# A change to a kernel

A Trainium2 kernel in raw Bass. Each change is traced through the code before it is run; then its result is given, and at the end why.

## The inputs

The reference program's inputs, by name, type and shape:

~~~text
x: float32 [8, 128, 256]
ctx_2048: float32 [8, 128, 256]
g_xattn: float32 [2]
g_ffn: float32 [2]
L0_xattn_ln_w: float32 [256]
L0_xattn_ln_b: float32 [256]
L0_xattn_wq: float32 [2048, 256]
L0_xattn_wq_scale: float32 []
L0_xattn_q_in_scale: float32 [256]
L0_xattn_wqx: float32 [2048, 256]
L0_xattn_wqx_scale: float32 []
L0_xattn_qx_in_scale: float32 [256]
L0_xattn_wk: float32 [1024, 256]
L0_xattn_wk_scale: float32 []
L0_xattn_k_in_scale: float32 [256]
L0_xattn_wv: float32 [1024, 256]
L0_xattn_wv_scale: float32 []
L0_xattn_v_in_scale: float32 [256]
L0_xattn_w_kv_x: float32 [2048, 256]
L0_xattn_qln_w: float32 [128]
L0_xattn_qln_b: float32 [128]
L0_xattn_kln_w: float32 [128]
L0_xattn_kln_b: float32 [128]
L0_xattn_qxln_w: float32 [128]
L0_xattn_qxln_b: float32 [128]
L0_xattn_kxln_w: float32 [128]
L0_xattn_kxln_b: float32 [128]
L0_xattn_wproj: float32 [256, 4096]
L0_xattn_proj_w_scale: float32 []
L0_xattn_proj_in_scale: float32 []
L0_xattn_proj_smooth: float32 [4096]
L0_ffn_Wg: float32 [8, 256]
L0_ffn_W1: float32 [8, 176, 256]
L0_ffn_W2: float32 [8, 176, 256]
L0_ffn_W3: float32 [8, 256, 176]
L1_xattn_WQ: float32 [128, 128]
L1_xattn_WK: float32 [128, 128]
L1_xattn_WV: float32 [128, 128]
L1_ffn_gate_weight: float32 [8, 256]
L1_ffn_wi: float32 [8, 256, 1024]
L1_ffn_wo: float32 [8, 1024, 256]
~~~

## The kernel

This version passes the check below. Parts that the changes do not touch are left out, as marked.

~~~python
import concourse.bass as bass
from concourse import mybir
from contextlib import ExitStack
F32 = mybir.dt.float32
F32R = mybir.dt.float32r
BF16 = mybir.dt.bfloat16
U16 = mybir.dt.uint16
U32 = mybir.dt.uint32
ALU = mybir.AluOpType
ACT = mybir.ActivationFunctionType
AX = mybir.AxisListType
P = 128
NB, DM = 8, 256
KD = DM // P
G, DH = 8, 128
EPS = 1e-5
CONSTS = (-0.5, EPS, 0.5, 1.0 / DH, 0.25, 0.5, 1.0 / DM, 0.25)
FP8_MAX = 448.0
PARAM_COLS = dict(ln_w=KD, ln_b=KD, in_scale=4 * KD, w_scale=4, q_w=1, q_b=1, k_w=1, k_b=1,
                  qx_w=1, qx_b=1, kx_w=1, kx_b=1, smooth=4 * G, g_xattn=2, g_ffn=2, proj_in=1, proj_w=1)
NPARAM = sum(PARAM_COLS.values())
E0, H0 = 8, 176
HID = E0 * H0
NJ = HID // P
TB = 512
NBLK, TPB = NB * P // TB, TB // P
E1, I1, CAP = 8, 1024, 160
NI = I1 // P
HALF = CAP // 2
TABLE_COLS = dict(mask=3 * P, iota_e=E1, tri=P)
NTABLE = sum(TABLE_COLS.values())
def flamingo(nc, x_in, ctxT_in, params_in, wqkv_in, wkvx_in, wproj_in, ident_in, w12_in, w3_in, wg_in, sel_in,
             table_in, ctx_in, wqkv1_in, gw_in, wiwo_in, out):
    es = ExitStack()
    with es:
        sems = {}
        def sem(name):
            return es.enter_context(nc.semaphore(name))
        def wait(eng, s, value):
            if isinstance(value, int) and value <= 0:
                return
            eng.wait_ge(s, value)
        top = [(nc.sbuf_base + 63) // 64 * 64]
        def place(name, shape, dt, at=None):
            size = 1
            for n in shape[1:]:
                size *= n
            size = (size * (2 if dt in (BF16, U16) else 4) + 31) // 32 * 32
            if at is None:
                at = top[0]
                top[0] += size
            return nc.alloc_sbuf_tensor_at(name, list(shape), dt, offset=at)
        X = place("X", [P, NB, DM], F32)
        ctx_at = top[0]
        CTXT = place("CTXT", [P, NB, KD, P], F32)
# ... lines 56 to 61 left out
        def param(name, j=None, n=1):
            a, b = col[name]
            return prm[:, a:b] if j is None else prm[:, a + j:a + j + n]
# ... lines 65 to 69 left out
        WH = place("WH", [P, G, KD, 768], F32R)
        WL = place("WL", [P, G, KD, 768], F32R)
        WX = place("WX", [P, G, KD, 256], F32)
        region1_end = slot_wp = top[0]
        WP = place("WP", [P, G, 4, DM], BF16)
# ... lines 75 to 77 left out
        QT = place("QT", [P, 2, 4, P], F32)
        KT = place("KT", [P, 2, 2, P], F32)
        V = place("V", [P, G, 2, DH], F32)
        prob = place("prob", [P, 2, 4, P], F32)
        PT = place("PT", [P, 2, 4, P], F32)
        stage = place("stage", [P, 3, 768], F32)
        XQ = place("XQ", [P, 4, KD, P], F32R)
        CT = place("CT", [P, KD, P], F32)
# ... lines 86 to 91 left out
        CAT = place("CAT", [P, 2, 4, P], BF16)
# ... lines 93 to 105 left out
        PS = es.enter_context(nc.psum_tensor("PS", [P, 8, 512], F32))
# ... lines 107 to 109 left out
        def over(name, shape, dt=F32):
            nonlocal at
            size = 1
            for n in shape[1:]:
                size *= n
            t = place(name, shape, dt, at=at)
            at += (size * (2 if dt in (BF16, U16) else 4) + 31) // 32 * 32
            return t
# ... lines 118 to 125 left out
        SLOT = 4 * (KD * I1 + NI * DM)
# ... lines 127 to 130 left out
        WI = [place(f"WI{e}", [P, KD, I1], F32, at=slots[e]) for e in range(E1)]
        WO = [place(f"WO{e}", [P, NI, DM], F32, at=slots[e] + 4 * KD * I1) for e in range(E1)]
        at = slot_rest + SLOT
        N = over("N", [P, NB, DM])
        NT = over("NT", [P, KD, NB * P])
        table = over("table", [P, NTABLE])
        tcol, n = {}, 0
# ... lines 138 to 140 left out
        WG = over("WG", [P, KD, E0])
        GW = over("GW", [P, KD, E1])
# ... lines 143 to 145 left out
        zeros = over("zeros", [P, DM])
# ... lines 147 to 154 left out
        tri = over("tri", [P, P], BF16)
        ones = over("ones", [P, P], BF16)
# ... lines 157 to 160 left out
        NTH = place("NTH", [P, KD, NB * P], F32R, at=slot_rest)
        NTL = place("NTL", [P, KD, NB * P], F32R, at=slot_rest + 4 * KD * NB * P)
        WTE = over("WTE", [16, NB * P], F32R)
        SEL = over("SEL", [16, HID], F32R)
        selraw_at = at
        sA = over("sA", [P, 2, TB])
        tB = over("tB", [P, 2, TB])
        HHH = over("HHH", [P, 2, TB], F32R)
        HHL = over("HHL", [P, 2, TB], F32R)
# ... lines 170 to 173 left out
        CTX = place("CTX", [P, NB, DM], F32, at=ctx_at)
        at = work_at
        assert 2 * KD * NB * P <= KD * I1 + NI * DM
        QK = over("QK", [P, 2, 2, DM])
        VT = over("VT", [P, 2, 2, P])
# ... lines 179 to 184 left out
        DT = over("DT", [P, 2, KD, CAP])
        ET = over("ET", [P, 2, KD, CAP])
        HM = over("HM", [P, NI, CAP])
        DIN = over("DIN", [P, E1, 2, DM])
        EO = place("EO", [HALF, 2, 2, DM], F32, at=ctx_at)
        assert at <= nc.sbuf_usable_end, at
        GR = place("GR", [P, NB, DM], F32, at=region2)
        ein = nc.dram_tensor("ein", [E1 * CAP, DM], F32, kind="Internal").ap()
        eout = nc.dram_tensor("eout", [E1 * CAP, DM], F32, kind="Internal").ap()
# ... lines 194 to 213 left out
        MARKS = ("sums", "diff", "d2", "scaled", "var", "eps", "rstd")
        h_marks, ln_marks = [[sem(f"{kind}_{m}") for m in MARKS] for kind in ("heads", "ln")]
        hstd, ln_rstd = h_marks[-1], ln_marks[-1]
        MEAN, RSTD = 4, 8
        norm5_done, nbias_done, negative_done = sem("norm5_done"), sem("nbias_done"), sem("negative_done")
        LATER = 2 * NB
# ... lines 220 to 224 left out
        Z = {n: sem(n) for n in names}
# ... lines 226 to 234 left out
        LAG_NORM, LAG_T, LAG_S, LAG_EXP, LAG_PT, LAG_O, LAG_ROUND, LAG_F = 1, 2, 3, 4, 5, 6, 7, 8
        def schedule(eng, step):
            for g in range(G):
                step(0, g, 0)
            with eng.Fori(1, NB - 1) as b:
                for g in range(G):
                    step(b, g, 1)
            for g in range(G):
                step(NB - 1, g, 2)
            for g in range(LAG_F):
                step(NB, g, 3)
        def unit(b, g, lag, kind):
            if kind == 0 and g < lag or kind == 3 and g >= lag:
                return None
            ub = b if g >= lag else b - 1
            return G * b + (g - lag), (g - lag) % G, ub
        LAG_SC, LAG_SM, LAG_VT, LAG_PV, LAG_N3, LAG_G3 = 1, 2, 3, 4, 5, 6
        def schedule1(step):
            for n in range(NB + LAG_G3):
                step(n, lambda lag, n=n: n - lag if 0 <= n - lag < NB else None)
        EARLY = NB - 1
        PARTS = [range(EARLY), range(EARLY, NB), range(TPB), range(TPB, NB)] + [range(b, b + 1) for b in range(NB)]
        BANKS = ((0, 3), (3, 3), (6, 2))
# ... lines 258 to 260 left out
        def _(sp):
# ... lines 262 to 277 left out
            def expert_weights(e):
                sp.dma_start(WI[e][:, :, :], wiwo_in[e, :, 0:KD * I1].rearrange("p (k i) -> p k i", k=KD))\
                    .then_inc(wiwo_in_s[e], 16)
                sp.dma_start(WO[e][:, :, :], wiwo_in[e, :, KD * I1:].rearrange("p (c o) -> p c o", c=NI))\
                    .then_inc(wiwo_in_s[e], 16)
# ... lines 283 to 286 left out
            sp.wait_ge(P_done, NB * G)
            sp.dma_start(WG[:, :, :], wg_in).then_inc(Z["wg_in_s"], 16)
            sp.dma_start(table[:, :], table_in).then_inc(Z["table_in_s"], 16)
            sp.dma_start(GW[:, :, :], gw_in).then_inc(Z["gw_in_s"], 16)
# ... lines 291 to 296 left out
            expert_weights(2)
            sp.wait_ge(Z["zeroed"], 1)
            for e in range(E1):
                for h in range(2):
                    at = CAP * e + HALF * h
                    sp.dma_start(ein[at:at + HALF], zeros[0:HALF, :]).then_inc(ein_zero, 16)
            sp.wait_ge(Z["w12h"], NJ)
            sp.wait_ge(Z["w12l"], NJ)
            expert_weights(3)
            sp.wait_ge(Z["y_done"], NBLK * NJ)
            for e in (0, 4, 5, 6):
                expert_weights(e)
# ... lines 309 to 323 left out
        def _(pool):
# ... lines 325 to 328 left out
            def mean_rstd(u, rows, stats, n, kind, ready, marks, negative=None, ready_at=None):
# ... lines 330 to 332 left out
                pool.wait_ge(ready, ready_at or u + 1)
                tt(rows(3, 1), stats(1, 1), stats(4, 1), ALU.subtract).then_inc(hdiff, 1)
                tt(rows(0, 2), stats(1, 2), stats(4, 2), ALU.add).then_inc(hsums, 1)
                pool.wait_ge(hdiff, u + 1)
                tt(rows(2, 1), rows(3, 1), rows(3, 1), ALU.mult).then_inc(hd2, 1)
                pool.wait_ge(hsums, u + 1)
                pool.wait_ge(hd2, u + 1)
                tt(rows(4, 3), rows(0, 3), const(2 + 3 * kind, 3), ALU.mult).then_inc(hscaled, 1)
                if negative is not None:
                    tt(negative, rows(0, 1)[:, 0, n - 1:n], consts[:, 0, 0:1], ALU.mult).then_inc(negative_done, 1)
                pool.wait_ge(hscaled, u + 1)
                tt(rows(7, 1), rows(5, 1), rows(6, 1), ALU.add).then_inc(hvar, 1)
                pool.wait_ge(hvar, u + 1)
                tt(rows(9, 1), rows(7, 1), const(1, 1), ALU.add).then_inc(heps, 1)
                pool.wait_ge(heps, u + 1)
                tt(rows(8, 1), rows(9, 1), const(0, 1), ALU.pow).then_inc(hrstd, 1)
            def heads(u, r):
                wait(pool, norm_done, u - 1)
                wait(pool, norm5_done, u - 1)
                mean_rstd(u, lambda i, m: sm[:, r, i:i + m], lambda i, m: st[:, r, :, i:i + m]
                          .rearrange("p n f -> p f n"), 6, 0, stats_done, h_marks, negative=nbias[:, r, 0:1])
                pool.wait_ge(hstd, u + 1)
                pool.wait_ge(negative_done, u + 1)
                nc.gpsimd.tensor_tensor(nbias[:, r, 1:2], nbias[:, r, 0:1], sm[:, r, RSTD, 5:6], ALU.mult)\
                    .then_inc(nbias_done, 1)
            def batch_rstd(c, j):
                mean_rstd(2 * c + j, lambda i, m: lsm[:, j, i:i + m].unsqueeze(2),
                          lambda i, m: lst[:, j, i:i + m].unsqueeze(2), 1, 1, ln_stats, ln_marks)
            def part_rstd(u):
                t0, t1 = PARTS[u][0], PARTS[u][-1] + 1
                mean_rstd(LATER + u, lambda i, m: sm8[:, i:i + m, t0:t1], lambda i, m: st8[:, t0:t1, i:i + m]
                          .rearrange("p n f -> p f n"), t1 - t0, 1, st_done, ln_marks,
                          ready_at=u + 1)
            batch_rstd(0, 0)
            batch_rstd(0, 1)
            def step(b, g, kind):
                if kind == 0 and g < 4:
                    nc.gpsimd.dma_start(WP[:, 2 * g:2 * g + 2], wproj_in[:, 2 * g:2 * g + 2]).then_inc(wp_in[g], 16)
                at = unit(b, g, LAG_NORM, kind)
                if at:
                    heads(at[0], at[1] % 2)
                if kind < 2 and g < 2:
                    batch_rstd(b + 1, g)
                if kind == 3 and g == 0:
                    part_rstd(0)
# ... lines 378 to 402 left out
        def _(act):
# ... lines 404 to 407 left out
            def split_high(n):
                g, k = divmod(n, KD)
                act.wait_ge(stage_in[n % 3], 16 * (n // 3 + 1))
                for t, (a, b) in enumerate(((0, 256), (256, 384), (384, 512), (512, 768))):
                    last = nc.scalar.activation(WH[:, g, k, a:b], stage[:, n % 3, a:b], ACT.Identity,
                                                scale=wsc[:, t * KD + k:t * KD + k + 1])
                last.then_inc(wh_done, 1)
            def evacuate_projection(u, g):
                wait(act, norm_done, u - 1)
                wait(act, norm5_done, u - 1)
                wait(act, O_done, u - 6)
                act.wait_ge(P_done, u + 1)
                nc.scalar.activation(raw[:, g % 2], pP[:, :, 0:384], ACT.Identity)
                nc.scalar.activation(V[:, g], pP[:, :, 384:512], ACT.Identity).then_inc(evP_done, 1)
            def exponentials(u, g):
                wait(act, PT_done, u - 1)
                act.wait_ge(max_done, u + 1)
                for j in range(4):
                    last = nc.scalar.activation(prob[:, g % 2, j], pS[:, j], ACT.Exp, bias=nmax[:, g % 2, j:j + 1],
                                                accum_out=psum_[:, g % 2, j:j + 1])
                last.then_inc(exp_done, 1)
            def evacuate_queries(u, g):
                wait(act, S_done, u - 1)
                act.wait_ge(T_done, u + 1)
                for j in range(2):
                    last = nc.scalar.activation(QT[:, g % 2, 2 * j:2 * j + 2].rearrange("p j s -> p (j s)"),
                                                pTq[:, 256 * j:256 * j + 256], ACT.Identity,
                                                scale=qaff[:, 2 * j:2 * j + 1], bias=qaff[:, 2 * j + 1:2 * j + 2])
                last.then_inc(evTq_done, 1)
            def evacuate_keys(u, g):
                wait(act, S_done, u - 1)
                for j, name in enumerate(("k", "kx")):
                    last = nc.scalar.activation(KT[:, g % 2, j], pTk[:, P * j:P * j + P], ACT.Identity,
                                                scale=param(name + "_w"), bias=param(name + "_b"))
                last.then_inc(evTk_done, 1)
            def normalise_last(u, g):
                wait(act, T_done, u - 1)
                act.wait_ge(nbias_done, u + 1)
                nc.scalar.activation(nrm[:, g % 2, 5], raw[:, g % 2, 1, 2 * DH:3 * DH], ACT.Identity,
                                     scale=sm[:, g % 2, RSTD, 5:6], bias=nbias[:, g % 2, 1:2]).then_inc(norm5_done, 1)
            def prep_lnT(c):
                wait(act, qi_y, c)
                for k in range(KD):
                    last = nc.scalar.activation(lnT[:, k], pTk[:, 256 + P * k:256 + P * k + P], ACT.Identity,
                                                scale=param("ln_w", k), bias=param("ln_b", k))
                last.then_inc(lnT_done, 1)
            def out_scale(u, g):
                wait(act, cat_done, u - 1)
                act.wait_ge(O_done, u + 1)
                for j in range(4):
                    last = nc.scalar.activation(cy[:, g % 2, P * j:P * j + P], pO[:, j], ACT.Identity,
                                                scale=rsm[:, 4 * g + j:4 * g + j + 1])
                last.then_inc(co_y, 1)
            def evacuate_probs(u, g):
                wait(act, O_done, u - 1)
                act.wait_ge(PT_done, u + 1)
                nc.scalar.activation(PT[:, g % 2], pPT[:, :, :], ACT.Identity).then_inc(evPT_done, 1)
            def tokens_transposed(u, dst, done):
                act.wait_ge(Z["n_T"], u + 1)
                for t0, t1 in ((0, TPB), (TPB, EARLY)) if u == 0 else ((EARLY, NB),):
                    src = PS[:, t0 // TPB:t0 // TPB + 3:2, P * (t0 % TPB):P * (t0 % TPB + t1 - t0)]
                    last = nc.scalar.activation(dst[:, :, P * t0:P * t1], src, ACT.Identity)
                last.then_inc(done, 1)
            def split_w12_high(j):
                c = slice(P * j, P * j + P)
                nc.scalar.activation(W12H[:, :, :, c], W12[:, :, :, c], ACT.Identity).then_inc(Z["w12h"], 1)
            def split_w3_high(j):
                nc.scalar.activation(W3H[:, j], W3[:, j], ACT.Identity).then_inc(Z["w3h"], 1)
            for n in range(KD):
# ... lines 477 to 481 left out
            def step(b, g, kind):
                if kind == 0 and g + 1 < G:
                    for k in range(KD):
                        split_high((g + 1) * KD + k)
# ... lines 486 to 494 left out
                if t:
                    evacuate_queries(t[0], t[1])
                    if kind < 2 and g == 3:
                        prep_lnT(b + 1)
                    evacuate_keys(t[0], t[1])
                hd = unit(b, g, LAG_NORM, kind)
                if hd:
                    normalise_last(hd[0], hd[1])
                if kind == 3 and g == 2:
                    tokens_transposed(0, NT, Z["nt_raw"])
            schedule(act, step)
            tokens_transposed(0, NTH, Z["nt_hi"])
            act.wait_ge(Z["w12_in_s"], 16 * KD)
            act.wait_ge(Z["w3_in_s"], 16)
            for j in range(4):
                split_w12_high(j)
                split_w3_high(j)
            tokens_transposed(1, NT, Z["nt_raw"])
            tokens_transposed(1, NTH, Z["nt_hi"])
            act.wait_ge(Z["gap_done"], 1)
            nc.scalar.activation(r8[:, 1], r8[:, 0], ACT.Exp).then_inc(Z["gap_exp"], 1)
            for j in range(4, NJ):
                split_w12_high(j)
                split_w3_high(j)
            act.wait_ge(Z["sel_done"], 1)
            for v in range(NBLK * NJ):
                act.wait_ge(Z["ab_done"], v + 1)
                if v >= 2:
                    act.wait_ge(Z["tb_done"], v - 1)
                nc.scalar.activation(sA[:, v % 2], PS[:, v % 2], ACT.Silu).then_inc(Z["silu_done"], 1)
                if v >= 2:
                    act.wait_ge(Z["y_done"], v - 1)
                act.wait_ge(Z["hh_raw"], v + 1)
                nc.scalar.activation(HHH[:, v % 2], tB[:, v % 2], ACT.Identity).then_inc(Z["hh_hi"], 1)
            def step1(n, live):
                b = live(LAG_SM)
                if b is not None:
                    q = b % 2
                    act.wait_ge(Z["nmax1"], b + 1)
                    nc.scalar.activation(pr[:, q, 0], pr[:, q, 0], ACT.Exp, bias=nm1[:, q, 0:1],
                                         accum_out=sm1[:, q, 0:1])
                    nc.scalar.activation(pr[:, q, 1:3], pr[:, q, 1:3], ACT.Exp, bias=nm1[:, q, 1:2],
                                         accum_out=sm1[:, q, 1:2]).then_inc(Z["exp1"], 1)
                b = live(LAG_G3)
                if b is not None:
                    act.wait_ge(Z["n_T"], b + 3)
                    nc.scalar.activation(NT[:, :, P * b:P * b + P],
                                         PS[:, 6, DM * (b % 2):DM * (b % 2) + DM].rearrange("p (k s) -> p k s", k=KD),
                                         ACT.Identity).then_inc(Z["nt_raw"], 1)
                b = live(LAG_VT)
                if b is not None:
                    wait(act, Z["pv1"], b - 1)
                    act.wait_ge(Z["t1_done"], b + 1)
# ... lines 548 to 561 left out
            def tokens_out(e):
                wait(act, Z["H_done"], 3 * (e - 1))
                act.wait_ge(Z["D_done"], e + 1)
                nc.scalar.activation(DT[:, e % 2], PS[:, 0, 0:KD * CAP].rearrange("p (k c) -> p k c", k=KD),
                                     ACT.Identity).then_inc(Z["dt_ev"], 1)
            def outputs_out(e):
                wait(act, Z["Y_done"], e - 1)
                act.wait_ge(Z["E_done"], e + 1)
                for m in range(KD):
                    last = nc.scalar.activation(ET[:, e % 2, m], PS[:, (4, 6)[m], 0:CAP], ACT.Identity)
                last.then_inc(Z["et_ev"], 1)
# ... lines 573 to 584 left out
        def _(dve):
# ... lines 586 to 599 left out
            def prep_stats(c):
                wait(dve, n1_done, c)
                dve.wait_ge(x_in_s[0 if isinstance(c, int) and c == 0 else 1], 16)
                nc.vector.bn_stats(lst[:, 0], X[:, c, :]).then_inc(ln_stats, 1)
            def prep_norm1(c):
                dve.wait_ge(ln_rstd, 2 * c + 1)
                nc.vector.tensor_scalar(n12[:, 0], X[:, c, :], lsm[:, 0, MEAN:MEAN + 1], lsm[:, 0, RSTD:RSTD + 1], ALU.subtract, ALU.mult)\
                    .then_inc(n1_done, 1)
                dve.wait_ge(n1_done, c + 1)
                nc.vector.bn_stats(lst[:, 1], n12[:, 0]).then_inc(ln_stats, 1)
            def prep_norm2(c):
                dve.wait_ge(ln_rstd, 2 * c + 2)
                nc.vector.tensor_scalar(n12[:, 1], n12[:, 0], lsm[:, 1, MEAN:MEAN + 1], lsm[:, 1, RSTD:RSTD + 1], ALU.subtract, ALU.mult)\
                    .then_inc(n2_done, 1)
            def clip(y, done):
                nc.vector.tensor_scalar(y, y, FP8_MAX, -FP8_MAX, ALU.min, ALU.max).then_inc(done, 1)
            def exponent(y, m, clip_done, done, n):
                dve.wait_ge(clip_done, n)
                nc.vector.tensor_scalar(m.bitcast(U16), y.bitcast(U16), 0x7F80, None, ALU.bitwise_and)\
                    .then_inc(done, 1)
            def magic(m, and_done, done, n):
                dve.wait_ge(and_done, n)
                nc.vector.tensor_scalar(m.bitcast(U16), m.bitcast(U16), float(0x3C80), float(0x0240), ALU.max, ALU.add)\
                    .then_inc(done, 1)
            def add_magic(y, m, m_done, done, n):
                dve.wait_ge(m_done, n)
                nc.vector.tensor_tensor(y, y, m, ALU.add).then_inc(done, 1)
            def prep_scale(c):
                dve.wait_ge(lnT_done, c + 1)
                dve.wait_ge(rsc_done, 1)
                nc.vector.tensor_tensor(qy[:, :].rearrange("p (t k s) -> p t k s", t=4, k=KD),
                                        lnT[:, :, :].unsqueeze(1).broadcast_to([P, 4, KD, P]),
                                        rsc[:, :].rearrange("p (t k) -> p t k", t=4).unsqueeze(3)
                                        .broadcast_to([P, 4, KD, P]), ALU.mult).then_inc(qi_y, 1)
            def prep_round(c):
                dve.wait_ge(qi_y, c + 1)
                clip(qy[:, :], qi_clip)
                exponent(qy[:, :], qm[:, :], qi_clip, qi_and, c + 1)
                magic(qm[:, :], qi_and, qi_m, c + 1)
                add_magic(qy[:, :], qm[:, :], qi_m, qi_t, c + 1)
            def prep_finish(c):
                wait(dve, P_done, G * c)
                dve.wait_ge(qi_t, c + 1)
                nc.vector.tensor_tensor(XQ[:, :, :, :].rearrange("p t k s -> p (t k s)"), qy[:, :], qm[:, :],
                                        ALU.subtract)
                dve.wait_ge(ctx_in_s[0 if isinstance(c, int) and c == 0 else 1], 16)
                nc.vector.tensor_copy(CT[:, :, :], CTXT[:, c]).then_inc(xq_done, 1)
            def split_low(n):
                g, k = divmod(n, KD)
                dve.wait_ge(wh_done, n + 1)
                for t, (a, b) in enumerate(((0, 256), (256, 384), (384, 512), (512, 768))):
                    last = nc.vector.scalar_tensor_tensor(WL[:, g, k, a:b], stage[:, n % 3, a:b],
                                                          wsc[:, t * KD + k:t * KD + k + 1],
                                                          WH[:, g, k, a:b].bitcast(F32), ALU.mult, ALU.subtract)
                last.then_inc(wl_done, 1)
            def maxima(u, g):
                wait(dve, exp_done, u - 1)
                dve.wait_ge(S_done, u + 1)
                nc.vector.tensor_reduce(nmax[:, g % 2], pS[:, :, :], AX.X, ALU.max, negate=True).then_inc(max_done, 1)
            def head_stats(u, g):
                wait(dve, hstd, u - 1)
                dve.wait_ge(evP_done, u + 1)
                for i in range(6):
                    last = nc.vector.bn_stats(st[:, g % 2, i], raw[:, g % 2, i // 3, (i % 3) * DH:(i % 3 + 1) * DH])
                last.then_inc(stats_done, 1)
            def head_norm(u, g):
                wait(dve, T_done, u - 1)
                dve.wait_ge(hstd, u + 1)
                for i in range(5):
                    last = nc.vector.tensor_scalar(nrm[:, g % 2, i], raw[:, g % 2, i // 3, (i % 3) * DH:(i % 3 + 1) * DH],
                                                   sm[:, g % 2, MEAN, i:i + 1], sm[:, g % 2, RSTD, i:i + 1],
                                                   ALU.subtract, ALU.mult)
                last.then_inc(norm_done, 1)
            def probs_norm(u, g):
                dve.wait_ge(rinv_done, u + 1)
                nc.vector.tensor_tensor(prob[:, g % 2], prob[:, g % 2],
                                        rinv[:, g % 2].unsqueeze(2).broadcast_to([P, 4, P]), ALU.mult)\
                    .then_inc(pn_done, 1)
            def out_finish(u, g):
                wait(dve, F_done, u - 1)
                dve.wait_ge(co_t, u + 1)
                nc.vector.tensor_tensor(CAT[:, g % 2].rearrange("p j s -> p (j s)"), cy[:, g % 2], cm[:, :],
                                        ALU.subtract).then_inc(cat_done, 1)
            def tile_stats(u, i):
                last = nc.vector.bn_stats(st8[:, i], X[:, i, :])
                if i == PARTS[u][-1]:
                    last.then_inc(st_done, 1)
            def tile_norms(u):
                dve.wait_ge(ln_rstd, LATER + u + 1)
                for i in PARTS[u]:
                    nc.vector.tensor_scalar(N[:, i], X[:, i, :], sm8[:, MEAN, i:i + 1], sm8[:, RSTD, i:i + 1],
                                            ALU.subtract, ALU.mult).then_inc(ln_done, 1)
            tt = nc.vector.tensor_tensor
            def tokens_low(u):
                t0, t1 = PARTS[u][0], PARTS[u][-1] + 1
                dve.wait_ge(Z["nt_raw"], u + 1)
                dve.wait_ge(Z["nt_hi"], u + 1)
                tt(NTL[:, :, P * t0:P * t1], NT[:, :, P * t0:P * t1], NTH[:, :, P * t0:P * t1].bitcast(F32),
                   ALU.subtract).then_inc(Z["nt_lo"], 1)
            prep_stats(0)
# ... lines 700 to 706 left out
            PREP = {0: prep_stats, 1: prep_norm1, 2: prep_norm2, 4: prep_scale, 6: prep_round}
            def step(b, g, kind):
                if kind in (1, 2) and g == 0:
                    prep_finish(b)
                mx, co, hd = (unit(b, g, lag, kind) for lag in (LAG_EXP, LAG_ROUND, LAG_NORM))
# ... lines 712 to 715 left out
                if co:
# ... lines 717 to 720 left out
                    magic(cm[:, :], co_and, co_m, n)
                if kind < 2 and g in PREP:
                    PREP[g](b + 1)
                if kind == 0 and g + 1 < G:
                    for k in range(KD):
                        split_low((g + 1) * KD + k)
# ... lines 727 to 735 left out
                if hd:
                    head_norm(hd[0], hd[1])
                if kind == 3 and g == 0:
                    for i in PARTS[0]:
                        dve.wait_ge(res_done, i + 2)
                        tile_stats(0, i)
                if kind == 3 and g == 1:
                    dve.wait_ge(P_done, G * NB)
                    tile_norms(0)
                f = unit(b, g, LAG_F, kind)
                if f and f[1] == G - 1:
                    dve.wait_ge(F_done, f[0] + 1)
                    dve.wait_ge(gate_done, 1)
# ... lines 749 to 752 left out
            def step_of(name):
                total[0] += 1
                counts[name] = total[0]
                return routing, 1
            def after(name):
                return routing, counts[name]
# ... lines 759 to 779 left out
            best(0)
            tt(r8[:, 0], mx8[:, :, 1], mx8[:, :, 0], ALU.subtract).then_inc(Z["gap_done"], 1)
            dve.wait_ge(Z["table_in_s"], 16)
            dve.wait_ge(*after("ixf_done"))
            for c in range(2):
                last = tt(oh8[:, c], over_tiles(tcol["iota_e"]), bc(ixf[:, :, c], [P, NB, 8]), ALU.is_equal)
            last.then_inc(*step_of("eq_done"))
            dve.wait_ge(Z["gap_exp"], 1)
            nc.vector.tensor_scalar(r8[:, 2], r8[:, 1], 1.0, None, ALU.add).then_inc(*step_of("gap_den"))
            dve.wait_ge(*after("gap_den"))
            nc.vector.reciprocal(r8[:, 3], r8[:, 2]).then_inc(*step_of("gap_p1"))
            dve.wait_ge(*after("gap_p1"))
            tt(r8[:, 4], r8[:, 3], r8[:, 1], ALU.mult).then_inc(*step_of("gap_p2"))
            dve.wait_ge(*after("gap_p2"))
            dve.wait_ge(*after("eq_done"))
            for c in range(2):
                last = tt(oh8[:, c], oh8[:, c], bc(r8[:, 3 + c], [P, NB, 8]), ALU.mult)
            last.then_inc(*step_of("eqw_done"))
            dve.wait_ge(*after("eqw_done"))
            tt(w8[:, :, :], oh8[:, 0], oh8[:, 1], ALU.add).then_inc(*step_of("w_done"))
            dve.wait_ge(*after("w_done"))
            nc.vector.tensor_copy(w8h[:, :, :], w8[:, :, :]).then_inc(*step_of("w_hi"))
            dve.wait_ge(*after("w_hi"))
            nc.vector.tensor_copy(w8p[:, :, 0], w8h[:, :, :].bitcast(F32))
            tt(w8p[:, :, 1], w8[:, :, :], w8h[:, :, :].bitcast(F32), ALU.subtract).then_inc(Z["w_parts"], 1)
            dve.wait_ge(Z["sel_in_s"], 16)
            nc.vector.tensor_copy(SEL[:, :], selraw[:, :]).then_inc(Z["sel_done"], 1)
            dve.wait_ge(Z["w_T"], 1)
            for h in range(2):
                last = nc.vector.tensor_copy(WTE[:, TB * h:TB * h + TB], PS[0:16, 5 + h])
            last.then_inc(Z["w_te"], 1)
            dve.wait_ge(gate_done, 1)
            def add_mixture(blk):
                dve.wait_ge(Z["y_done"], NJ * blk + NJ)
                for i in range(TPB):
                    xi = X[:, TPB * blk + i, :]
                    last = nc.vector.scalar_tensor_tensor(xi, PS[:, 6 + i // 2, DM * (i % 2):DM * (i % 2) + DM],
                                                          gate[:, 2:3], xi, ALU.mult, ALU.add)
                last.then_inc(Z["x2_done"], 1)
            def block_stats(blk):
                dve.wait_ge(Z["x2_done"], blk + 1)
                for i in range(TPB):
                    last = nc.vector.bn_stats(st8[:, TPB * blk + i], X[:, TPB * blk + i, :])
                last.then_inc(st_done, 1)
            nc.vector.tensor_copy(tri[:, :], tcol["tri"])
            nc.vector.memset(ones[:, :], 1.0).then_inc(Z["tri_done"], 1)
            nc.vector.memset(zeros[:, :], 0.0).then_inc(Z["zeroed"], 1)
            for v in range(NBLK * NJ):
                dve.wait_ge(Z["silu_done"], v + 1)
                if v >= 2:
                    dve.wait_ge(Z["hh_done"], v - 1)
                tt(tB[:, v % 2], sA[:, v % 2], PS[:, 2 + v % 2], ALU.mult).then_inc(Z["tb_done"], 1)
                dve.wait_ge(Z["tb_done"], v + 1)
                dve.wait_ge(Z["wt_done"], v + 1)
                tt(tB[:, v % 2], tB[:, v % 2], PS[:, 4 + v % 2], ALU.mult).then_inc(Z["hh_raw"], 1)
                if v == NJ:
                    add_mixture(0)
                if v >= 2:
                    dve.wait_ge(Z["y_done"], v - 1)
                dve.wait_ge(Z["hh_hi"], v + 1)
                tt(HHL[:, v % 2], tB[:, v % 2], HHH[:, v % 2].bitcast(F32), ALU.subtract)\
                    .then_inc(Z["hh_done"], 1)
                if v == NJ:
                    block_stats(0)
                if v == NJ + 2:
                    tile_norms(2)
            add_mixture(1)
            block_stats(1)
            def step1(n, live):
                if n == TPB - 1:
                    tile_norms(3)
                b = live(LAG_SM)
                if b is not None:
# ... lines 853 to 860 left out
                if b is not None:
                    q = b % 2
                    wait(dve, Z["t1_done"], b - 1)
                    dve.wait_ge(Z["s1_done"], b + 1)
                    tt(pr[:, q], PS[:, 2, 0:3 * P].rearrange("p (j s) -> p j s", j=3),
                       tcol["mask"].rearrange("p (j s) -> p j s", j=3), ALU.add).then_inc(Z["masked"], 1)
                    dve.wait_ge(Z["masked"], b + 1)
                    nc.vector.tensor_reduce(nm1[:, q, 0:1], pr[:, q, 0], AX.X, ALU.max, negate=True)
                    nc.vector.tensor_reduce(nm1[:, q, 1:2], pr[:, q, 1:3], AX.XY, ALU.max, negate=True)\
                        .then_inc(Z["nmax1"], 1)
                if live(LAG_N3) is not None and n < NB:
                    tile_norms(FIRST_N3 + live(LAG_N3))
                b = live(LAG_PV)
                if b is not None:
# ... lines 875 to 878 left out
                    tile_stats(FIRST_N3 + b, b)
                if live(LAG_N3) is not None and n >= NB:
                    tile_norms(FIRST_N3 + live(LAG_N3))
            schedule1(step1)
            best(1)
            dve.wait_ge(*after("ixf_done"))
            tt(oh8[:, 1], over_tiles(tcol["iota_e"]), bc(ixf[:, :, 0], [P, NB, 8]), ALU.is_equal)\
                .then_inc(*step_of("oh_done"))
            tt(oh8[:, 0], sc8[:, :, :], bc(mx8[:, :, 0], [P, NB, 8]), ALU.subtract).then_inc(Z["l_sub"], 1)
            dve.wait_ge(*after("oh_done"))
            nc.vector.tensor_copy(oh16[:, :, :], oh8[:, 1]).then_inc(Z["oh_b"], 1)
# ... lines 890 to 893 left out
            dve.wait_ge(Z["ranks_done"], 1)
            tt(w8[:, :, :], oh8[:, 1], PS[:, 5, 0:NB * 8].rearrange("p (i e) -> p i e", i=NB), ALU.mult)\
                .then_inc(*step_of("rk_mul"))
            dve.wait_ge(*after("rk_mul"))
# ... lines 898 to 903 left out
            dve.wait_ge(*after("rk_keep"))
            tt(r8[:, 5], r8[:, 4], r8[:, 3], ALU.mult).then_inc(*step_of("rk_a"))
            tt(r8[:, 6], r8[:, 1], r8[:, 3], ALU.mult).then_inc(*step_of("rk_b"))
            nc.vector.tensor_scalar(r8[:, 0], r8[:, 3], -float(E1 * CAP), float(E1 * CAP), ALU.mult, ALU.add)\
                .then_inc(*step_of("rk_out"))
# ... lines 909 to 911 left out
            dve.wait_ge(*after("rk_c"))
            tt(idx[:, 0], r8[:, 7], r8[:, 0], ALU.add)
            nc.vector.tensor_copy(idx[:, 1], r8[:, 7]).then_inc(Z["idx_done"], 1)
            nc.vector.tensor_scalar(r8[:, 2], r8[:, 6], gate[:, 3:4], None, ALU.mult).then_inc(*step_of("wgt_done"))
            def rows_out(e):
                wait(dve, eo_out[e % 2], 16 * (e // 2))
                dve.wait_ge(Z["Y_done"], e + 1)
                nc.vector.tensor_copy(EO[:, e % 2], PS[0:HALF, 5].rearrange("p (h o) -> p h o", h=2))\
                    .then_inc(Z["eo_ev"], 1)
# ... lines 921 to 923 left out
            for i in range(NB):
                dve.wait_ge(gathered[i], 32 if i < 4 or i >= NB - 2 else 16)
                nc.vector.scalar_tensor_tensor(X[:, i, :], GR[:, i, :], r8[:, 2, i:i + 1], X[:, i, :],
                                               ALU.mult, ALU.add).then_inc(Z["fin_done"], 1)
        @block.tensor
        def _(pe):
# ... lines 930 to 935 left out
            def project(u, g, b):
                if g == 0:
                    pe.wait_ge(xq_done, b + 1)
                wait(pe, evP_done, u)
                if isinstance(u, int) and u < G:
                    pe.wait_ge(wl_done, KD * (g + 1))
                    pe.wait_ge(wx_in[g], 16)
                for t, (bank, a, w0, w1) in enumerate(((0, 0, 0, 256), (0, 256, 256, 384), (0, 384, 384, 512),
                                                       (1, 0, 512, 768))):
                    for k in range(KD):
                        for W in (WL, WH):
                            mm(pP[:, bank, a:a + w1 - w0], XQ[:, t, k], W[:, g, k, w0:w1],
                               start=(k == 0 and W is WL), stop=(k == KD - 1 and W is WH))
                for k in range(KD):
                    last = mm(pP[:, 1, 256:512], CT[:, k], WX[:, g, k], start=(k == 0), stop=(k == KD - 1))
                last.then_inc(P_done, 1)
            def transpose_heads(u, g, b, kind, gs):
# ... lines 953 to 955 left out
                wait(pe, evTk_done, u)
                if kind < 2 and gs == 3:
                    pe.wait_ge(n2_done, b + 2)
                    wait(pe, lnT_done, b + 1)
# ... lines 960 to 967 left out
            def scores(u, g):
                pe.wait_ge(evTq_done, u + 1)
                pe.wait_ge(evTk_done, u + 1)
                wait(pe, exp_done, u)
                for j in range(4):
                    last = mm(pS[:, j], QT[:, g % 2, j], KT[:, g % 2, j // 2], start=True, stop=True)
                last.then_inc(S_done, 1)
            def transpose_probs(u, g):
                pe.wait_ge(pn_done, u + 1)
                wait(pe, evPT_done, u)
                for j in range(4):
                    last = nc.tensor.transpose(pPT[:, j], prob[:, g % 2, j], ident[:, :])
                last.then_inc(PT_done, 1)
            def values(u, g):
                pe.wait_ge(evPT_done, u + 1)
                wait(pe, co_y, u)
                for j in range(2):
                    last = mm(pO[:, 2 * j:2 * j + 2], V[:, g, j], PT[:, g % 2, 2 * j:2 * j + 2], start=True, stop=True)
                last.then_inc(O_done, 1)
            def output(u, g, b):
                pe.wait_ge(cat_done, u + 1)
                if g == 0:
                    pe.wait_ge(res_done, b + 1)
                pe.wait_ge(wp_in[g // 2], 16)
                for j in range(4):
                    last = mm(pF[:, 0:DM], CAT[:, g % 2, j], WP[:, g, j], start=(g == 0 and j == 0),
                              stop=(g == G - 1 and j == 3))
                last.then_inc(F_done, 1)
            def gate_scores(i, W):
                for k in range(KD):
                    last = mm(PS[:, 4, 8 * i:8 * i + 8], NT[:, k, P * i:P * i + P], W[:, k],
                              start=(k == 0), stop=(k == KD - 1))
                if i == NB - 1:
                    last.then_inc(Z["scores_done"], 1)
            def transpose_tokens(u):
                pe.wait_ge(ln_done, PARTS[u][-1] + 1)
                for k in range(KD):
                    for i in PARTS[u]:
                        at = P * (i % TPB)
                        last = nc.tensor.transpose(PS[:, 2 * k + i // TPB, at:at + P], N[:, i, P * k:P * k + P],
                                                   ident[:, :])
                last.then_inc(Z["n_T"], 1)
            def step(b, g, kind):
                f, o, t, pt, p, s = (unit(b, g, lag, kind) for lag in (LAG_F, LAG_O, LAG_T, LAG_PT, 0, LAG_S))
                if o:
                    values(o[0], o[1])
                if pt:
                    transpose_probs(pt[0], pt[1])
                if f:
                    output(*f)
                if p:
                    project(*p)
                if t:
                    transpose_heads(t[0], t[1], b, kind, g)
                if s:
                    scores(s[0], s[1])
                if kind == 3 and g == 2:
                    pe.wait_ge(evP_done, G * NB)
                    pe.wait_ge(evTq_done, G * NB)
                    pe.wait_ge(evTk_done, G * NB)
                    transpose_tokens(0)
                if kind == 3 and g >= 4:
                    pe.wait_ge(exp_done, G * NB)
                    pe.wait_ge(Z["nt_raw"], 1)
                    pe.wait_ge(Z["wg_in_s"], 16)
                    for i in PARTS[0][2 * (g - 4):2 * (g - 3)]:
                        gate_scores(i, WG)
            schedule(pe, step)
            transpose_tokens(1)
            pe.wait_ge(Z["nt_raw"], 2)
            gate_scores(EARLY, WG)
            def inputs(v, blk, j):
                pe.wait_ge(Z["w12l"], j + 1)
                if v >= 2:
                    pe.wait_ge(Z["tb_done"], v - 1)
                for which in range(2):
                    n = 0
                    for k in range(KD):
                        for W, NN in ((W12L, NTH), (W12H, NTL), (W12H, NTH)):
                            last = mm(PS[:, 2 * which + v % 2], W[:, k, which, P * j:P * j + P],
                                      NN[:, k, TB * blk:TB * blk + TB], start=(n == 0), stop=(n == 5))
                            n += 1
                last.then_inc(Z["ab_done"], 1)
            def weights(v, blk, j):
                if v >= 2:
                    pe.wait_ge(Z["hh_raw"], v - 1)
                mm(PS[:, 4 + v % 2], SEL[:, P * j:P * j + P], WTE[:, TB * blk:TB * blk + TB], start=True, stop=True)\
                    .then_inc(Z["wt_done"], 1)
            def mixed(v, j):
                pe.wait_ge(Z["hh_done"], v + 1)
                pe.wait_ge(Z["w3l"], j + 1)
                for i in range(TPB):
                    for n, (H, W) in enumerate(((HHH, W3L), (HHL, W3H), (HHH, W3H))):
                        last = mm(PS[:, 6 + i // 2, DM * (i % 2):DM * (i % 2) + DM], H[:, v % 2, P * i:P * i + P],
                                  W[:, j], start=(j == 0 and i % 2 == 0 and n == 0), stop=(j == NJ - 1 and n == 2),
                                  skip_group_check=True)
                last.then_inc(Z["y_done"], 1)
            def queries_keys(b):
                pe.wait_ge(ln_done, NB + b + 1)
                wait(pe, Z["qk_ev"], b)
                mm(PS[:, 0, 0:DM], WQ1[:, 0], N[:, b, :], start=True, stop=True)
                mm(PS[:, 0, DM:2 * DM], WQ1[:, 1], CTX[:, b], start=True, stop=True).then_inc(Z["qkv_done"], 1)
            pe.wait_ge(Z["nt_hi"], 2)
            pe.wait_ge(Z["nt_lo"], 2)
            for v in range(2):
                inputs(v, 0, v)
            pe.wait_ge(Z["w_parts"], 1)
            for i in range(NB):
                last = nc.tensor.transpose(PS[0:16, 5 + i // 4, P * (i % 4):P * (i % 4) + P],
                                           w8p[:, i].rearrange("p a e -> p (a e)"), ident[:, :])
            last.then_inc(Z["w_T"], 1)
            pe.wait_ge(Z["w_te"], 1)
            pe.wait_ge(Z["sel_done"], 1)
            for v in range(2):
                weights(v, 0, v)
            for v in range(NBLK * NJ):
                blk, j = divmod(v, NJ)
                if v + 2 < NBLK * NJ:
                    inputs(v + 2, (v + 2) // NJ, (v + 2) % NJ)
                    weights(v + 2, (v + 2) // NJ, (v + 2) % NJ)
                if j == 0 and blk:
                    pe.wait_ge(Z["x2_done"], blk)
                if v == NBLK * NJ - 1:
                    pe.wait_ge(Z["wqkv1_in_s"], 16)
                    pe.wait_ge(Z["ctx1_in_s"], 16)
                    pe.wait_ge(Z["tb_done"], v)
                    queries_keys(0)
                mixed(v, j)
            def step1(n, live):
                b = live(LAG_G3)
                if b is not None:
                    pe.wait_ge(ln_done, 2 * NB + b + 1)
                    pe.wait_ge(Z["nt_raw"], b + 2)
                    for k in range(KD):
                        at = DM * (b % 2) + P * k
                        last = nc.tensor.transpose(PS[:, 6, at:at + P], N[:, b, P * k:P * k + P], ident[:, :])
                    last.then_inc(Z["n_T"], 1)
                b = live(LAG_VT)
                if b is not None:
                    q = b % 2
# ... lines 1108 to 1135 left out
                if b is not None:
                    pe.wait_ge(Z["nt_raw"], b + 3)
                    gate_scores(b, GW)
            pe.wait_ge(Z["gw_in_s"], 16)
            schedule1(step1)
            pe.wait_ge(Z["oh_b"], 1)
            pe.wait_ge(Z["tri_done"], 1)
            flat = oh16[:, :, :].rearrange("p i e -> p (i e)")
            mm(PS[:, 5, 0:NB * 8], tri[:, :], flat, start=True, stop=False)
            for d in range(1, NB):
                last = mm(PS[:, 5, 8 * d:NB * 8], ones[:, :], flat[:, 0:8 * (NB - d)], start=False, stop=(d == NB - 1))
            last.then_inc(Z["ranks_done"], 1)
            def dispatch(e):
                pe.wait_ge(ein_in[min(e, 1)], 16 + 16)
                wait(pe, Z["dt_ev"], e)
                for k in range(KD):
                    for h in range(2):
                        at = CAP * k + HALF * h
                        last = nc.tensor.transpose(PS[:, 0, at:at + HALF], DIN[0:HALF, e, h, P * k:P * k + P],
                                                   ident[0:HALF, 0:HALF])
                last.then_inc(Z["D_done"], 1)
            def up(e):
                pe.wait_ge(Z["dt_ev"], e + 1)
                pe.wait_ge(wiwo_in_s[e], 16 + 32)
                for bank, (c0, n) in enumerate(BANKS):
                    wait(pe, Z["gelu_done"], 3 * (e - 1) + bank + 1)
                    for c in range(c0, c0 + n):
                        for k in range(KD):
                            last = mm(PS[:, 1 + bank, CAP * (c - c0):CAP * (c - c0) + CAP],
                                      WI[e][:, k, P * c:P * c + P], DT[:, e % 2, k],
                                      start=(k == 0), stop=(k == KD - 1))
                    last.then_inc(Z["H_done"], 1)
            def down(e):
                wait(pe, Z["et_ev"], e)
                for bank, (c0, n) in enumerate(BANKS):
                    pe.wait_ge(Z["gelu_done"], 3 * e + bank + 1)
                    for c in range(c0, c0 + n):
                        for m in range(KD):
                            last = mm(PS[:, (4, 6)[m], 0:CAP], WO[e][:, c, P * m:P * m + P], HM[:, c],
                                      start=(c == 0), stop=(c == NI - 1))
                last.then_inc(Z["E_done"], 1)
            def rows(e):
                pe.wait_ge(Z["et_ev"], e + 1)
                wait(pe, Z["eo_ev"], e)
                for h in range(2):
                    for m in range(KD):
                        last = nc.tensor.transpose(PS[0:HALF, 5, DM * h + P * m:DM * h + P * m + P],
                                                   ET[:, e % 2, m, HALF * h:HALF * h + HALF], ident[:, :])
                last.then_inc(Z["Y_done"], 1)
# ... lines 1185 to 1193 left out
_OUT = (NB, P, DM)
def kernel(**inputs):
    import numpy as np
    import concourse.bacc as bacc
    from concourse.bass_utils import run_bass_kernel_spmd as run
    a = {k: np.asarray(v) for k, v in inputs.items()}
    def cols(name, n):
        return a[name].reshape(n, P).T
    def same(v, n):
        return np.broadcast_to(v.reshape(1, n), (P, n))
    L = "L0_xattn_"
# ... lines 1205 to 1212 left out
    def by_group(w, n):
        return w.reshape(G, n, KD, P).transpose(3, 0, 2, 1)
# ... lines 1215 to 1242 left out
    aps = [nc.dram_tensor(k, v.shape, mybir.dt.from_np(v.dtype), kind="ExternalInput").ap() for k, v in ins.items()]
    out = nc.dram_tensor("out", _OUT, F32, kind="ExternalOutput").ap()
# ... lines 1245 to 1248 left out
~~~

## The check

Each version is built for the chip and then run in the instruction-level simulator with its race detector on. The run must end, and the outputs must be finite and agree with the reference within bounds. A version can fail by a data race, a semaphore race, a deadlock, NaN or inf, wrong values, a read of memory that it has not written, or a refusal by the build. The simulator fills memory that was never written with NaN and refuses most reads of bytes that still belong to an earlier tile.

## Change 1, to the kernel above

~~~diff
--- before.py
+++ after.py
@@ -513,16 +513,23 @@
             tokens_transposed(1, NTH, Z["nt_hi"])
             act.wait_ge(Z["gap_done"], 1)
             nc.scalar.activation(r8[:, 1], r8[:, 0], ACT.Exp).then_inc(Z["gap_exp"], 1)
-            for j in range(4, NJ):
+            for j in range(4, 6):
                 split_w12_high(j)
                 split_w3_high(j)
             act.wait_ge(Z["sel_done"], 1)
-            for v in range(NBLK * NJ):
+            def silu(v):
                 act.wait_ge(Z["ab_done"], v + 1)
                 if v >= 2:
                     act.wait_ge(Z["tb_done"], v - 1)
                 nc.scalar.activation(sA[:, v % 2], PS[:, v % 2], ACT.Silu).then_inc(Z["silu_done"], 1)
+            for v, late in ((0, range(6, 9)), (1, range(9, NJ))):
+                silu(v)
+                for j in late:
+                    split_w12_high(j)
+                    split_w3_high(j)
+            for v in range(NBLK * NJ):
                 if v >= 2:
+                    silu(v)
                     act.wait_ge(Z["y_done"], v - 1)
                 act.wait_ge(Z["hh_raw"], v + 1)
                 nc.scalar.activation(HHH[:, v % 2], tB[:, v % 2], ACT.Identity).then_inc(Z["hh_hi"], 1)
@@ -804,6 +811,16 @@
             tt(w8p[:, :, 1], w8[:, :, :], w8h[:, :, :].bitcast(F32), ALU.subtract).then_inc(Z["w_parts"], 1)
             dve.wait_ge(Z["sel_in_s"], 16)
             nc.vector.tensor_copy(SEL[:, :], selraw[:, :]).then_inc(Z["sel_done"], 1)
+            def times_silu(v):
+                dve.wait_ge(Z["silu_done"], v + 1)
+                if v >= 2:
+                    dve.wait_ge(Z["hh_done"], v - 1)
+                tt(tB[:, v % 2], sA[:, v % 2], PS[:, 2 + v % 2], ALU.mult).then_inc(Z["tb_done"], 1)
+            nc.vector.tensor_copy(tri[:, :], tcol["tri"])
+            nc.vector.memset(ones[:, :], 1.0).then_inc(Z["tri_done"], 1)
+            nc.vector.memset(zeros[:, :], 0.0).then_inc(Z["zeroed"], 1)
+            times_silu(0)
+            times_silu(1)
             dve.wait_ge(Z["w_T"], 1)
             for h in range(2):
                 last = nc.vector.tensor_copy(WTE[:, TB * h:TB * h + TB], PS[0:16, 5 + h])
@@ -821,14 +838,9 @@
                 for i in range(TPB):
                     last = nc.vector.bn_stats(st8[:, TPB * blk + i], X[:, TPB * blk + i, :])
                 last.then_inc(st_done, 1)
-            nc.vector.tensor_copy(tri[:, :], tcol["tri"])
-            nc.vector.memset(ones[:, :], 1.0).then_inc(Z["tri_done"], 1)
-            nc.vector.memset(zeros[:, :], 0.0).then_inc(Z["zeroed"], 1)
             for v in range(NBLK * NJ):
-                dve.wait_ge(Z["silu_done"], v + 1)
                 if v >= 2:
-                    dve.wait_ge(Z["hh_done"], v - 1)
-                tt(tB[:, v % 2], sA[:, v % 2], PS[:, 2 + v % 2], ALU.mult).then_inc(Z["tb_done"], 1)
+                    times_silu(v)
                 dve.wait_ge(Z["tb_done"], v + 1)
                 dve.wait_ge(Z["wt_done"], v + 1)
                 tt(tB[:, v % 2], tB[:, v % 2], PS[:, 4 + v % 2], ALU.mult).then_inc(Z["hh_raw"], 1)
@@ -1026,14 +1038,16 @@
                     pe.wait_ge(evTq_done, G * NB)
                     pe.wait_ge(evTk_done, G * NB)
                     transpose_tokens(0)
-                if kind == 3 and g >= 4:
+                if kind == 3 and g in (5, 7):
                     pe.wait_ge(exp_done, G * NB)
                     pe.wait_ge(Z["nt_raw"], 1)
                     pe.wait_ge(Z["wg_in_s"], 16)
-                    for i in PARTS[0][2 * (g - 4):2 * (g - 3)]:
+                    for i in PARTS[0][0:2] if g == 5 else PARTS[0][2:5]:
                         gate_scores(i, WG)
             schedule(pe, step)
             transpose_tokens(1)
+            for i in PARTS[0][5:]:
+                gate_scores(i, WG)
             pe.wait_ge(Z["nt_raw"], 2)
             gate_scores(EARLY, WG)
             def inputs(v, blk, j):
@@ -1076,14 +1090,16 @@
                 last = nc.tensor.transpose(PS[0:16, 5 + i // 4, P * (i % 4):P * (i % 4) + P],
                                            w8p[:, i].rearrange("p a e -> p (a e)"), ident[:, :])
             last.then_inc(Z["w_T"], 1)
+            inputs(2, 0, 2)
             pe.wait_ge(Z["w_te"], 1)
             pe.wait_ge(Z["sel_done"], 1)
             for v in range(2):
                 weights(v, 0, v)
             for v in range(NBLK * NJ):
                 blk, j = divmod(v, NJ)
+                if v + 3 < NBLK * NJ:
+                    inputs(v + 3, (v + 3) // NJ, (v + 3) % NJ)
                 if v + 2 < NBLK * NJ:
-                    inputs(v + 2, (v + 2) // NJ, (v + 2) % NJ)
                     weights(v + 2, (v + 2) // NJ, (v + 2) % NJ)
                 if j == 0 and blk:
                     pe.wait_ge(Z["x2_done"], blk)
~~~

### Trace

1. The diff, hunk by hunk.
   - ACT, splits: only `split_w12_high`/`split_w3_high` 4 and 5 stay before `sel_done`. Splits 6 to 8 follow `silu(0)` and 9 to `NJ`-1 follow `silu(1)`; the loop calls `silu(v)` only from v = 2. Touched: sA, PS banks 0/1, W12H, W3H, `silu_done`, `w12h`, `w3h`.
   - DVE, before `w_T`: `times_silu` is defined; tri, ones and zeros are filled earlier; `times_silu(0)` and `(1)` run earlier. Touched: tB, banks 2/3, `tb_done`, `tri_done`, `zeroed`.
   - DVE loop: the first product is issued only for v >= 2.
   - PE, gate scores: tiles 0-1 at g = 5, 2-4 at g = 7, 5-6 after `transpose_tokens(1)`. Touched: bank 4, NT.
   - PE, mixture: `inputs(2, 0, 2)` after `w_T`, then `inputs(v + 3)` in the loop. Touched: banks 0 to 3, `ab_done`.

2. Counts. HID = 8 * 176 = 1408, so NJ = 11; NBLK = 8 * 128 / 512 = 2, giving 22 trips. Split indices 0-3, 4-5, 6-8 and 9-10 cover each of 0..10 once, in rising order, so `w12h` and `w3h` still reach 11 and value j + 1 still means split j. `silu` runs for 0, 1, then 2..21. PE `inputs` runs for 0, 1, 2, then 3..21 (v + 3 < 22 ends at v = 18). Each index once, in order.

3. Does PE's early `inputs(2)` overwrite a bank still being read? It writes banks 0 and 2, which `inputs(0)` filled. It waits `tb_done >= v - 1` = 1. That increment sits on the product that reads sA[0] and bank 2, and DVE issued it only after `silu_done >= 1`, which follows the ACT read of bank 0. Both readers are therefore finished. `inputs(3)` waits `tb_done >= 2` for banks 1 and 3. For general v the wait is the same, so issuing one trip earlier costs waiting and no safety.

4. Start-up deadlock, each queue in order.
   - PE: inputs 0 and 1, then transposes (`w_parts`), then `inputs(2)` (w12l >= 3, tb_done >= 1), then `w_te`.
   - DVE: `w_parts`, SEL copy and `sel_done`, tri/ones/zeros, `times_silu(0)`, `times_silu(1)`, then `w_T`.
   - ACT: splits 0-5, `sel_done`, `silu(0)`, splits 6-8, `silu(1)`, splits 9-10, then `hh_raw >= 1`.

   DVE's `times_silu(1)` needs `silu_done` 2, hence `ab_done` 2, which PE issues before its transposes. Neither needs `w_te` or `hh_raw`. The transposes need only `w_parts`, given before. `w12l` 3 needs high splits 0-2, which are ahead of `sel_done` on ACT. The code that makes `w12l`/`w3l` is left out; its input order j is unchanged. No cycle.

5. Steady state. PE trip v waits `tb_done >= v + 2`, given at the start of DVE trip v + 2, so DVE trip v + 1 must finish without PE trip v.
   - v = 1: DVE trip 2 needs `silu_done` 3. `silu(2)` needs `ab_done` 3 (the early inputs) and `tb_done` 1, and follows HHH(1), which needs `hh_raw` 2. `weights(1)` was issued before the loop. DVE trip 1 has no `y_done` wait.
   - v = 2: DVE trip 3 follows trip 2, which needs `wt_done` 3 (`weights(2)`, PE trip 0), and `y_done` 1 on DVE and ACT (`mixed(0)`, PE trip 0). Met.
   - General: trip v + 1 needs `wt_done` v + 2, from `weights(v + 1)` in PE trip v - 1, and `y_done` v, from `mixed(v - 1)` in PE trip v - 1. Both precede the blocked wait. The slack is exactly zero trips, and it holds.

6. The block change is the awkward spot: does `add_mixture(0)` close a cycle? DVE trip 11 waits there for `y_done` 11, given by `mixed(10)`. PE trip 10 first waits `tb_done` 12, which DVE gives at the start of trip 11, ahead of `add_mixture`. `weights(12)` needs `hh_raw` 11 and `mixed(10)` needs `hh_done` 11, both from trip 10. So `y_done` 11 arrives. PE trip 11 waits `tb_done` 13 from DVE trip 12, after `add_mixture(0)` and `block_stats(0)`; those need no PE work of trip 11. `mixed(11)` then waits `x2_done` 1. `tile_norms(2)` ends DVE trip 13 and waits the Pool statistics for `st_done`; Pool's call order there is not printed, but `st_done` for this part came in trip 11.

7. End of the loop. At v = 21 PE waits `tb_done` 21 and `queries_keys(0)` writes bank 0. The last user of bank 0 is v = 20, whose `times_silu(20)` gives 21. `inputs(21)` uses banks 1 and 3. Sound.

8. tB and sA reuse. `times_silu(2)` overwrites tB[0] after waiting `hh_done` 1, and that HHL product followed `hh_hi` 1. `silu(2)` overwrites sA[0] after `tb_done` 1. The second product still waits `tb_done >= v + 1` and `wt_done >= v + 1`, so it does not rely on queue order on VectorE, which the Trainium skill warns gives no safe read-after-write.

9. sA starts at `selraw_at`, so selraw probably shares its bytes. ACT still waits `sel_done` before `silu(0)`, and tB is written only after `silu_done` 1. Could sA or tB lie on W12 or W3, still being split at 6-10? Their placement is not printed. ACT's splitting is now later than `silu(0)`, yet `silu(0)` was never gated on the low splits finishing: `ab_done` 1 asks only for `w12l` 1. The names at that address point to selraw, and the SP refill `expert_weights(3)` still waits for all 11 of `w12h` and `w12l`.

10. The earlier tri, ones and zeros writes no longer follow `w_T`. What was in those bytes belongs to the attention phase. DVE has passed `best(0)`, which must read the gate scores; its wait is in a left-out line, but the scores come after every `output` matmul on PE. TCOL is covered by the printed `table_in_s` wait. `zeroed` merely releases SP sooner.

11. Gate scores. PARTS[0] is range(7): slices 0:2, 2:5 and 5: cover 0..6. Tiles 5 and 6 have no waits beside them, but the g = 7 step on the same queue waited `exp_done` 64, `nt_raw` 1 and `wg_in_s`; `nt_raw` 1 covers tiles 0-6 of NT. `scores_done` remains on tile 7, last, and matmuls complete in program order by the Trainium skill's TensorE page. Each tile's k = 0, 1 pair is adjacent, so a later start clearing bank 4's written-bits breaks no open sum. `weights(0)` reaches bank 4 only after `w_te`, which follows `best(0)` on DVE.

12. Weighing. No count, bank or cycle fails in the printed lines. The riskiest new access is `inputs(v + 3)` running ahead with two bank pairs; `pe.wait_ge(Z["tb_done"], v - 1)` closes it, and step 5 shows that wait can always be met. The remaining risk is in left-out Pool code and placements. The forecast is a pass.

Verdict before the run: it passes the check (chance of passing: 88 in 100).

### Result

The version passed the check.

## Why change 1 passed

A near version deadlocked:

~~~text
DeadlockException: Deadlock detected!
simulate(): machine quiescent with 22 timeline(s) still parked — deadlock:
  core 0 I-2068: parked on SemWait { wait: SyncWait { sync_type: semaphore, id: 203, ant_name: Some("hh_raw"), wait_mode: sem_ge_imm, wait_value: Some(1), wait_reg: None }, receive_overhead_ns: 8 }
  core 0 I-248: parked on SemWait { wait: SyncWait { sync_type: semaphore, id: 188, ant_name: Some("w12h"), wait_mode: sem_ge_imm, wait_value: Some(11), wait_reg: None }, receive_overhead_ns: 0 }
[cut]
~~~

From that version to this one:

~~~diff
--- before.py
+++ after.py
@@ -518,14 +518,17 @@
                 split_w3_high(j)
             act.wait_ge(Z["sel_done"], 1)
-            for v in range(NBLK * NJ):
+            def silu(v):
                 act.wait_ge(Z["ab_done"], v + 1)
                 if v >= 2:
                     act.wait_ge(Z["tb_done"], v - 1)
                 nc.scalar.activation(sA[:, v % 2], PS[:, v % 2], ACT.Silu).then_inc(Z["silu_done"], 1)
-                if v < 2:
-                    for j in range(6, 9) if v == 0 else range(9, NJ):
-                        split_w12_high(j)
-                        split_w3_high(j)
+            for v, late in ((0, range(6, 9)), (1, range(9, NJ))):
+                silu(v)
+                for j in late:
+                    split_w12_high(j)
+                    split_w3_high(j)
+            for v in range(NBLK * NJ):
                 if v >= 2:
+                    silu(v)
                     act.wait_ge(Z["y_done"], v - 1)
                 act.wait_ge(Z["hh_raw"], v + 1)
~~~

The tightest place is the start-up order on the scalar queue. DVE now runs `times_silu(1)` before `dve.wait_ge(Z["w_T"], 1)`, so the copies that give `w_te` stand behind `silu_done` 2. PE's `weights(0, ...)` waits for `w_te`, and DVE's `hh_raw` 1 needs `wt_done` 1. ACT must therefore issue `silu(1)` before its first `act.wait_ge(Z["hh_raw"], v + 1)`. The line `for v, late in ((0, range(6, 9)), (1, range(9, NJ))):` with `silu(v)` does that.

The near version kept the silu inside the main loop. After silu 0 and splits 6 to 8 its ACT queue waits for `hh_raw` 1 with silu 1 behind it. The cycle is ACT on `hh_raw` 1, DVE on `silu_done` 2, PE on `w_te`. The message shows `I-2068` on `hh_raw` with value 1, likely this ACT wait. `I-248` on `w12h` with value 11 is likely SP's wait: splits 9 and 10 are also behind ACT's wait, so the count stays at 9. The DVE and PE waits are not in the cut message.

The rule comes from the code: each queue runs its waits in order, so a wait must not stand before the instruction that its own signal needs. In the original kernel DVE gave `hh_raw` 1 before it waited for `silu_done` 2, so no such cycle existed.

On a chip. No chip run of this version is shown, and a pass in the simulator leaves that open.

The trace in hindsight. The forecast was right. Step 4 decided it: it sets `silu(1)` ahead of `hh_raw >= 1` and finds no cycle.

Step 5 is false: "given at the start of DVE trip v + 2". `inputs(v + 3)` waits `tb_done` v + 2, which `times_silu(v + 1)` gives at the start of trip v + 1. Only trip v must finish, and away from the block change it needs PE trip v - 2, so there "The slack is exactly zero trips" should read one trip.

Step 10 is false: "the scores come after every `output` matmul". Tiles 0-1 at g = 5 precede the outputs of g = 6 and 7; tiles 2 to 7 follow every output, so `scores_done`, on tile 7, does too.

Step 9 rests on unprinted placements and step 10 on the unprinted wait in `best(0)`; the pass settles both for the simulator only.

To carry over. When work is moved ahead of a hand-over on one engine's queue, follow each wait it brings to the engine that must signal it, and check that the signalling instruction does not stand behind a wait that needs that same hand-over.
